# A change to a kernel

A Trainium2 kernel in raw Bass. Each change is traced through the code before it is run; then its result is given, and at the end why.

## The inputs

The reference program's inputs, by name, type and shape:

~~~text
x: float32 [1250, 512]
src: int32 [40000]
dst: int32 [40000]
L0_gnn_Wk: float32 [512, 256]
L0_gnn_bk: float32 [256]
L0_gnn_Wq: float32 [512, 256]
L0_gnn_bq: float32 [256]
L0_gnn_Wv: float32 [512, 256]
L0_gnn_bv: float32 [256]
L0_gnn_Wa: float32 [256, 512]
L0_gnn_ba: float32 [512]
L0_gnn_Wf: float32 [512, 512]
L0_gnn_bf: float32 [512]
L0_mix_Wq: float32 [512, 512]
L0_mix_bq: float32 [512]
L0_mix_Wk: float32 [512, 512]
L0_mix_bk: float32 [512]
L0_mix_Wv: float32 [512, 512]
L0_mix_bv: float32 [512]
L0_mix_Wo: float32 [512, 512]
L0_mix_bo: float32 [512]
L0_ffn_ln1_g: float32 [512]
L0_ffn_ln1_b: float32 [512]
L0_ffn_Wr: float32 [512, 64]
L0_ffn_codebook: float32 [64, 64]
L0_ffn_W1: float32 [64, 512, 256]
L0_ffn_b1: float32 [64, 256]
L0_ffn_W2: float32 [64, 256, 512]
L0_ffn_b2: float32 [64, 512]
L0_ffn_Ws1: float32 [512, 1024]
L0_ffn_bs1: float32 [1024]
L0_ffn_Ws2: float32 [1024, 512]
L0_ffn_bs2: float32 [512]
L0_ffn_ffln_g: float32 [512]
L0_ffn_ffln_b: float32 [512]
L0_ffn_Wf1: float32 [512, 256]
L0_ffn_bf1: float32 [256]
L0_ffn_Wf2: float32 [256, 512]
L0_ffn_bf2: float32 [512]
~~~

## The kernel

This version passes the check below. Parts that the changes do not touch are left out, as marked.

~~~python
from contextlib import ExitStack
import numpy as np
import concourse.bass as bass
from concourse import mybir
F32 = mybir.dt.float32
F32R = mybir.dt.float32r
BF16 = mybir.dt.bfloat16
F16 = mybir.dt.float16
I32 = mybir.dt.int32
U32 = mybir.dt.uint32
ALU = mybir.AluOpType
ACT = mybir.ActivationFunctionType
AX = mybir.AxisListType
N, D, P = 1250, 512, 125
T = N // P
KD = D // 128
EDGES = 40000
EC = EDGES // P
EG = 4
GE = EC // EG
W = 20
NB = 10
CX_DVE = 3
CB = 6
WN = W * NB
SLOTS = 3
HEADS, DK = 8, 32
E, TOPK, DFF, DSH = 64, 2, 256, 1024
R = 64
PAIRS0 = E // 2
NP = 52
NB_MAX = 2 * NP
NOBODY = 1 << 20
CHUNKS = [(0, 500), (500, 500), (1000, 250)]
NQ = 1280
THIRDS = [(0, 416), (416, 416), (832, 418)]
WIDE = 448
SETS = HEADS // 2 * len(THIRDS)
TINY = 1.2e-38
COLS = {}
for _name, _n in (("mbq", 4), ("gbq", 2), ("gbk", 2), ("ba", 4), ("bs1", 8), ("bf1", 2), ("g1", 4),
                  ("b1ln", 4), ("gf", 4), ("bfln", 4)):
    COLS[_name] = (sum(n for _, n in COLS.values()), _n)
NCOLS = sum(n for _, n in COLS.values())
ROWS = {"mbk": 0, "mbv": 1, "mbo": 2, "gbf": 3, "bs2": 4, "bf2": 5, "gbv": 6}
class Turns:
    def __init__(self, *stretches):
        self.place, self.who, self.of = {}, [], []
        for ring, base, plan in stretches:
            first = len(self.who)
            for name, consumers in plan:
                for who in consumers:
                    self.place.setdefault(name, []).append(len(self.who))
                    self.who.append(who)
                    self.of.append((ring, base, first))
    def bank(self, name, i):
        g = self.place[name][i]
        ring, base, first = self.of[g]
        return base + (g - first) % ring
    def before(self, name, i):
        g = self.place[name][i]
        ring, _, first = self.of[g]
        return g - ring if g - ring >= first else None
    def filled(self, name, i):
        return self.place[name][i] + 1
    def read(self, g):
        return self.who[g], self.who[:g + 1].count(self.who[g])
    def group_read(self, name, i):
        return self.read(self.place[name][i])
TURNS = Turns((6, 0, [
# ... lines 71 to 109 left out
RING = 6
YB = 8
NORMS = [(0,), (1,), (2, 3), (4, 5), (6, 7), (8, 9)]
def steps_before():
    after = {"mix_q": [0] * 4 + [1, 2] * 4, "mix_kv": [1, 2, 1, 2, 2, 1, 2, 1, 2, 2] * 2,
             "mix_wo": [2, 1, 2, 1, 2, 1, 2, 1, 2, 2], "gnn_qk": [1] * 12, "gnn_v": [1, 1, 1, 0, 1, 1, 1, 0, 1, 1]}
    table, n = {}, 0
    for name in ("mix_q", "mix_kv", "mix_wo", "gnn_qk", "gnn_v"):
        for i, k in enumerate(after[name]):
            table[name, i] = range(n, n + k)
            n += k
    assert n == GE, n
    return table
STEPS = steps_before()
def parts_beside():
    parts = []
    for c, first in enumerate((8, 8, 12, 16)):
# ... lines 127 to 137 left out
BESIDE = parts_beside()
def at_least(eng, sem, value):
    if not isinstance(value, int) or value > 0:
        eng.wait_ge(sem, value)
def block_kernel(nc, A, out):
    ctx = ExitStack()
    with ctx:
        KB = 1024
        base = nc.sbuf_base + (-nc.sbuf_base) % 64
        def at(name, shape, dt, offset):
            return nc.alloc_sbuf_tensor_at(name, shape, dt, offset=base + int(offset))
        def sem(name):
            return ctx.enter_context(nc.semaphore(name))
        fixed = [0]
        def keep(name, shape, dt):
            size = int(np.prod(shape[1:])) * mybir.dt.size(dt)
            off = fixed[0]
            fixed[0] += size + (-size) % 64
            return at(name, shape, dt, off)
# ... lines 157 to 159 left out
        XR = keep("XR", [P, T, D], F32)
# ... lines 161 to 187 left out
        G = fixed[0]
        def ph(name, shape, dt, kb):
            return at(name, shape, dt, G + kb * KB)
        xs = ph("xs", [P, T, D], F32, 0)
        xn = ph("xn", [P, T, D], F32, 20)
        xnT = ph("xnT", [128, KD, N], F32, 40)
        gW = ph("gW", [128, 3, KD, HEADS * DK], F32, 60)
        mW = ph("mW", [128, 3, KD, D], F32, 72)
        mWo = ph("mWo", [128, KD, D], F32, 72)
        V = ph("V", [P, T, HEADS // 2, 3, DK], F32, 80)
# ... lines 198 to 214 left out
        ends = ph("ends", [P, 2, GE], F32, 104.25)
        key = ph("key", [P, EC], F32, 104.875)
        low = ph("low", [P, EC], F16, 106.125)
        iotaW = ph("iotaW", [P, WN], F16, 106.75)
        iotaL = ph("iotaL", [P, 128, EG], F16, 107.25)
        ohA = ph("ohA", [P, SLOTS, 128, EG], BF16, 108.25)
        ohB = ph("ohB", [P, SLOTS, EG, WN], BF16, 111.25)
        Cx = ph("Cx", [128, NB, N + W], F32, 116)
        C = ph("C", [P, T, NQ], F32, 20)
        aggT = ph("aggT", [128, 2, NQ], F32, 70)
        Kst = ph("Kst", [128, 4, N], F32R, 0)
        Qst = ph("Qst", [128, 4, N + 2], F32R, 96)
        att = ph("att", [P, 3, 2, 420], F32, 116)
        sumsT = ph("sumsT", [128, WIDE], F32, 125.875)
        rden = ph("rden", [128, WIDE], F32, 127.625)
        dens = ph("dens", [128, WIDE // 32], F32, 133.5)
        Wa_s = ph("Wa_s", [128, 2, D], F32, 129.5)
        h1T = ph("h1T", [128, KD, N], F32, 40)
        tf = ph("tf", [P, 2, D], F32, 30)
        W1 = [ph(f"W1_{u}", [128, KD, DFF], F32, 134 + 8 * u) for u in range(4)]
        W2 = [ph(f"W2_{u}", [128, 2, D], F32, 138 + 8 * u) for u in range(4)]
        Wf_s = ph("Wf_s", [128, KD, D], F32, 0)
        yz = ph("yz", [P, T, D], F32, 102)
        HM = ph("HM", [P, T, D], F32, 20)
        hT = ph("hT", [128, KD, N], F32, 60)
# ... lines 240 to 294 left out
        ps = ctx.enter_context(nc.psum_tensor("ps", [128, 8 * 512], F32))
        def bank(b, n, p=128, off=0):
            return ps[0:p, b * 512 + off:b * 512 + off + n]
        def set_of(n):
            i, s = divmod(n, T)
            return i, s, i // 3, *THIRDS[i % 3]
        def scores_of(n, w):
            o = (n % 3) * 1024
            return ps[0:P, o:o + 1024].rearrange("p (j n) -> p j n", j=2)[:, :, 0:w]
        def sums_of(i, p0, n, w):
            return bank(6 + i % 2, w, n + p0)[p0:p0 + n]
        qk_d = nc.dram_tensor("qk_d", [2, 2, 2 * 128, N], F32, kind="Internal").ap()
        z_d = nc.dram_tensor("z_d", [N, D], F32, kind="Internal").ap()
        y_d = nc.dram_tensor("y_d", [N * TOPK, D], F32, kind="Internal").ap()
# ... lines 309 to 324 left out
        feat_q = sem("feat_q")
        qT_made = sem("qT_made")
        tk_made, ek_made, kf_made = sem("tk_made"), sem("ek_made"), sem("kf_made")
        kv_summed, kvb_made = sem("kv_summed"), sem("kvb_made")
        kv_used = sem("kv_used")
        split_made = sem("split_made")
        qk_out = [sem(f"qk_out{i}") for i in range(4)]
        ends_local, ends_made = sem("ends_local"), sem("ends_made")
        cx_zero = sem("cx_zero")
        oh_made, c_sum, c_read = sem("oh_made"), sem("c_sum"), sem("c_read")
        levels_made, cx_made = sem("levels_made"), sem("cx_made")
        s_made, s_exp, att_made, att_used = sem("s_made"), sem("s_exp"), sem("att_made"), sem("att_used")
        head_kept = sem("head_kept")
        st_used = sem("st_used")
        wr_scaled, hT_scaled, hT_scaled2 = sem("wr_scaled"), sem("hT_scaled"), sem("hT_scaled2")
        z_made, z_out = sem("z_made"), sem("z_out")
        gap_made, gap_exp, m_made = sem("gap_made"), sem("gap_exp"), sem("m_made")
        comb_made, slots_made = sem("comb_made"), sem("slots_made")
        blocks_made, base_kept, passed_made, owner_made = sem("blocks_made"), sem("base_kept"), sem("passed_made"), sem("owner_made")
        gat_made = sem("gat_made")
        zg_in = [sem(f"zg_in{u}") for u in range(2)]
        idxg_made, idxs_made = sem("idxg_made"), sem("idxs_made")
        tr_done, tr_read, h_done, h_read = sem("tr_done"), sem("tr_read"), sem("h_done"), sem("h_read")
        x_done, x_read, e_done, e_read = sem("x_done"), sem("x_read"), sem("e_done"), sem("e_read")
        y_out = [sem(f"y_out{u}") for u in range(2)]
# ... lines 350 to 354 left out
        def col(name, i, n=1, p=128):
            o = COLS[name][0] + i
            return cols[0:p, o:o + n]
        def row(name, n=D):
            return rows[0:P, ROWS[name], 0:n]
        PARTS = [(0, 112), (112, P)]
        @blk.sync
        def _(sp):
# ... lines 363 to 382 left out
            for h in range(HEADS):
# ... lines 384 to 388 left out
                for j in range(4):
                    d = h * DK
                    sp.dma_start(Kst[32 * j:32 * j + 32, h % 4, :].bitcast(F32), qk_d[1, j // 2, d:d + DK, :]).then_inc(st_in[h % 4], 16)
                    sp.dma_start(Qst[32 * j:32 * j + 32, h % 4, 0:N].bitcast(F32), qk_d[0, j % 2, d:d + DK, :]).then_inc(st_in[h % 4], 16)
            sp.wait_ge(st_used, 3)
            sp.dma_start(Wf_s[:, :, :], A["Wf"].rearrange("(p k) n -> p k n", k=KD)).then_inc(waf_in, 16)
            sp.wait_ge(att_used, SETS * T)
            sp.dma_start(Ws1_s[:, :, :], A["Ws1"].rearrange("(p k) n -> p k n", k=KD)).then_inc(ws1_in, 16)
            sp.wait_ge(filled, TURNS.filled("gnn_f", 9))
# ... lines 398 to 405 left out
            def owners(g):
                return nc.values_load_multi_w_load_instructions(
                    owner[0:1, 4 * g:4 * g + 4] if isinstance(g, int) else owner[0:1, bass.ds(4 * g, 4)],
                    engines=[mybir.EngineType.SP], min_val=0, max_val=E - 1,
                    skip_runtime_bounds_check_because="an expert's number, held to E - 1 as it is made")[1]
            def first_weights(e, s):
                sp.dma_start(W1[s][:, :, :], A["W1"][bass.ds(e, 1)].rearrange("e (p k) f -> p (e k) f", k=KD)).then_inc(w1_in[s], 16)
            def second_weights(e, s):
                sp.dma_start(W2[s][:, :, :], A["W2"][bass.ds(e, 1)].rearrange("e (p m) n -> p (e m) n", m=2)).then_inc(w2_in[s], 16)
            def group_weights(h):
                e = owners(h + 1)
                for u in range(2):
                    at_least(sp, h_done, 2 * h + u + 1)
                    first_weights(e[2 * u], 2 * u)
                    first_weights(e[2 * u + 1], 2 * u + 1)
                    at_least(sp, e_done, 2 * h + u + 1)
                    second_weights(e[2 * u], 2 * u)
                    second_weights(e[2 * u + 1], 2 * u + 1)
            for h in range(-1, PAIRS0 // 2 - 1):
                group_weights(h)
            H = sp.value_load(last[0:1, 0:1], min_val=PAIRS0 // 2 - 1, max_val=NP // 2 - 1)
# ... lines 427 to 445 left out
        def _(gp):
# ... lines 447 to 463 left out
            nc.gpsimd.partition_all_reduce(ends[:, :, :].rearrange("p a g -> p (a g)"), gm[:, :, :].rearrange("p a g -> p (a g)"),
                                           P, bass.bass_isa.ReduceOp.max)
            gp.drain().then_inc(ends_made, 1)
            gp.wait_ge(act_read, TURNS.group_read("xnT", 8)[1])
            gp.wait_ge(dve_read, TURNS.group_read("xnT", 9)[1])
            nc.gpsimd.memset(vt[:, :, :, 128:129], 1.0)
            gp.drain().then_inc(consts, 1)
            gp.wait_ge(rows_in, 16 * len(ROWS))
            gp.wait_ge(xr_set, T)
            gp.wait_ge(kv_summed, 1)
            for t in range(T):
                nc.gpsimd.tensor_tensor(XR[:, t, :], XR[:, t, :], row("mbo"), ALU.add).then_inc(xr_made, 1)
            for i in range(4):
                gp.wait_ge(split_made, i + 1)
                w, m = i // 2, i % 2
                gp.dma_start(qk_d[w, 0, 128 * m:128 * m + 128, :], qk_hi[:, i % 2, :].bitcast(F32)).then_inc(qk_out[i], 16)
                gp.dma_start(qk_d[w, 1, 128 * m:128 * m + 128, :], qk_lo[:, i % 2, :].bitcast(F32)).then_inc(qk_out[i], 16)
            z_v = z_d.rearrange("(t p) d -> t p d", p=P)
            for t in range(T):
                gp.wait_ge(z_made, t + 1)
                gp.dma_start(z_v[t], yz[:, t, :]).then_inc(z_out, 16)
            nc.gpsimd.iota(iotaE_i[:, :], pattern=[[1, E]], base=0, channel_multiplier=0)
            gp.wait_ge(z_out, 16 * T)
            gp.wait_ge(act_read, TURNS.group_read("hT", 7)[1])
            gp.wait_ge(dve_read, TURNS.group_read("hT", 9)[1])
            nc.gpsimd.iota(toki[:, :, :], pattern=[[1, TOPK], [TOPK * P, T]], base=0, channel_multiplier=TOPK)
            nc.gpsimd.iota(iotaB[:, :], pattern=[[1, NB_MAX]], base=0, channel_multiplier=0,
                           allow_small_or_imprecise_dtypes=True)
            nc.gpsimd.iota(iotaR[:, :], pattern=[[1, 128]], base=0, channel_multiplier=0,
                           allow_small_or_imprecise_dtypes=True)
# ... lines 494 to 513 left out
            def wait_alone(s, value, j):
                gp.wait_ge(s, value)
                nc.gpsimd.tensor_tensor(carry[:, j, :], eps[0:1, :], eps[0:1, :], ALU.add)
            def gather(u, idx):
                gp.indirect_dma_start(out=Zg[:, u, :], out_offset=None, in_=z_d,
                                      in_offset=bass.IndirectOffsetOnAxis(ap=idx, axis=0),
                                      bounds_check=N - 1, oob_is_err=False).then_inc(zg_in[u], 16)
            def scatter(u, idx):
                gp.indirect_dma_start(out=y_d, out_offset=bass.IndirectOffsetOnAxis(ap=idx, axis=0),
                                      in_=eo[:, u, :], in_offset=None,
                                      bounds_check=N * TOPK - 1, oob_is_err=False).then_inc(y_out[u], 16)
# ... lines 525 to 537 left out
            H = gp.value_load(last[0:1, 0:1], min_val=PAIRS0 // 2 - 1, max_val=NP // 2 - 1)
# ... lines 539 to 561 left out
        def _(v):
            V_ = nc.vector
            def reads(name, i):
                v.wait_ge(filled, TURNS.filled(name, i))
            def stats(src, mvt, tiles, made):
                for t in tiles:
                    V_.bn_stats(st[:, t, :], src[:, t, :])
                v.drain()
                for t in tiles:
                    V_.bn_aggr(mvt[:, t, :], st[:, t, :])
                v.drain().then_inc(made, 1)
            def inverse_std(count):
                v.wait_ge(ln_std, count)
                V_.reciprocal(rs[:, :], rs[:, :])
                v.drain()
            def normalise(dst, src, mvt, t):
                return V_.tensor_scalar(dst, src, mvt[:, t, 0:1], rs[:, t:t + 1], ALU.subtract, ALU.mult)
            V_.memset(Cx[:, 0:CX_DVE, :], 0.0)
            def x_stats(i):
                v.wait_ge(x_in[i], 16 * len(PARTS))
                stats(xs, mv, (2 * i, 2 * i + 1), ln_var)
            def x_scales(i):
                v.wait_ge(ln_std, i + 1)
                p = slice(2 * i, 2 * i + 2)
                V_.reciprocal(rs[:, p], rs[:, p])
                v.drain()
                V_.scalar_tensor_tensor(nb[:, p].unsqueeze(2), mv[:, p, 0:1], -1.0, rs[:, p].unsqueeze(2), ALU.mult, ALU.mult)
                V_.tensor_scalar(r1[:, p], rs[:, p], 1.0, None, ALU.add)
                v.drain().then_inc(rs_made, 1)
            def xnT_read(t):
                reads("xnT", t)
                V_.tensor_copy(xnT[:, :, t * P:t * P + P],
                               bank(TURNS.bank("xnT", t), 4 * P).rearrange("p (k n) -> p k n", k=4)).then_inc(dve_read, 1)
            def feature(i):
                c, m = divmod(i, KD)
                o, n = CHUNKS[c]
                v.wait_ge(feat_q, i + 1)
                V_.scalar_tensor_tensor(qT[:, m, o:o + n], eq[:, i % 2, 0:n], 1.0, rq[:, i % 2, 0:n],
                                        ALU.min, ALU.add).then_inc(qT_made, 1)
            for i in range(2):
                x_stats(i)
# ... lines 603 to 645 left out
            def one_hots(s, k):
                V_.tensor_tensor(ohA[:, s, :, :], iotaL[:, :, :], low[:, bass.ds(k, EG)].unsqueeze(1).to_broadcast([P, 128, EG]), ALU.is_equal)
                for j in range(EG):
                    i = V_.tensor_scalar(ohB[:, s, j, :], iotaW[:, :], key[:, bass.ds(k + j, 1)], None, ALU.is_equal)
                i.then_inc(oh_made, 1)
            def add_counts(b, o):
                V_.tensor_tensor(Cx[:, :, bass.ds(o, W)], Cx[:, :, bass.ds(o, W)],
                                 bank(b, WN).rearrange("p (q r) -> p q r", q=NB), ALU.add).then_inc(c_read, 1)
            offsets = []
            def offset(g):
                if g % 8 == 0:
                    offsets.extend(nc.values_load_multi_w_load_instructions(
                        place[0:1, g:g + 8], engines=[mybir.EngineType.DVE], min_val=0, max_val=N,
                        skip_runtime_bounds_check_because="the lowest sender of the group, which is under N")[1])
                return offsets[g]
            def counted_before(name, i, part=slice(None)):
                for g in STEPS[name, i][part]:
                    if g:
                        o = offset(g - 1)
                        v.wait_ge(c_sum, g)
                        if g >= 2:
                            v.wait_ge(c_read, g - 1)
                        add_counts(CB + (g - 1) % 2, o)
                    if g + 2 < GE:
                        one_hots((g + 2) % SLOTS, EG * (g + 2))
# ... lines 671 to 682 left out
            for t in range(T):
# ... lines 684 to 693 left out
                v.wait_ge(ek_made, t + 1)
                V_.scalar_tensor_tensor(kf[:, t % 2, :], ek[:, t % 2, :], 1.0, kf[:, t % 2, :], ALU.min, ALU.add).then_inc(kf_made, 1)
                counted_before("mix_kv", 2 * t + 1, slice(1, None))
            v.wait_ge(kv_summed, 1)
# ... lines 698 to 742 left out
            for t in range(T):
                reads("gnn_v", t)
                V_.tensor_tensor(V[:, t, :, 0:3:2, :], bank(TURNS.bank("gnn_v", t), HEADS * DK, P).rearrange("p (h j d) -> p h j d", j=2, d=DK),
                                 row("gbv", HEADS * DK).rearrange("p (h j d) -> p h j d", j=2, d=DK), ALU.add).then_inc(dve_read, 1)
                counted_before("gnn_v", t)
            o = offset(GE - 1)
# ... lines 749 to 751 left out
            L = v.value_load(levels[0:1, 0:1], min_val=1, max_val=N // W + 1)
            with v.If(L > 1):
                with v.Fori(1, L) as l:
                    v.drain()
                    V_.tensor_scalar(key[:, :], key[:, :], -float(WN), None, ALU.add)
                    V_.tensor_scalar(place_f[:, :], place_f[:, :], float(W), float(N), ALU.add, ALU.min)
                    v.drain()
                    V_.tensor_copy(place[:, :], place_f[:, :])
# ... lines 760 to 764 left out
                        add_counts(CB, o)
                        v.drain()
            v.drain().then_inc(cx_made, 1)
            for u in range(1, 30, 2):
                t, part = divmod(u, 3)
                n = 128 * (4, 4, 2)[part]
                reads("cT", u)
                V_.tensor_copy(C[:, t, 512 * part:512 * part + n], bank(TURNS.bank("cT", u), n, P)).then_inc(dve_read, 1)
            v.drain()
            v.wait_ge(act_read, TURNS.group_read("cT", 28)[1])
            V_.memset(ps[:, 6 * 512:].rearrange("p (b n) -> p b n", b=2)[:, :, THIRDS[2][1]:WIDE], 1.0)
            v.drain()
            def keep_heads(i, step):
                pair, (o, w) = i // 3, THIRDS[i % 3]
                w32 = w + -w % 32
                if step < 2:
                    if step == 0:
                        v.wait_ge(att_used, T * i + T)
                    c = slice(224 * step, (224, w32)[step])
                    V_.transpose(sumsT[:, c], sums_of(i, 0, 128, w32)[:, c])
                elif step == 2:
                    v.drain()
                    V_.tensor_scalar(dens[:, 0:w32 // 32], sumsT[:, 0:w32:32], TINY, None, ALU.add)
                    v.drain()
                    V_.reciprocal(dens[:, 0:w32 // 32], dens[:, 0:w32 // 32])
                elif step < 5:
                    if step == 3:
                        v.drain()
                    c = slice(7 * (step - 3), (7, w32 // 32)[step - 3])
                    V_.transpose(rden[:, 32 * c.start:32 * c.stop].rearrange("p (b q) -> p b q", q=32),
                                 dens[:, c].unsqueeze(2).to_broadcast([128, c.stop - c.start, 32]))
                else:
                    if step == 5:
                        v.drain()
                    j, half = divmod(step - 5, 2)
                    h = 2 * pair + j
                    c = slice(208 * half, (208, w)[half])
                    k = V_.scalar_tensor_tensor(aggT[32 * (h % 4):32 * (h % 4) + 32, h // 4, o + c.start:o + c.stop],
                                                sums_of(i, 96 * j, 32, w)[:, c], 0.0, rden[32 * j + 32:32 * j + 64, c], ALU.max, ALU.mult)
                    if step == 8:
                        k.then_inc(head_kept, 1)
            for n in range(SETS * T):
                i, s, pair, o, w = set_of(n)
                v.wait_ge(s_exp, n + 1)
                if n >= 3:
                    v.wait_ge(att_used, n - 2)
                V_.tensor_tensor(att[:, n % 3, :, 0:w], scores_of(n, w), C[:, s, o:o + w].unsqueeze(1).to_broadcast([P, 2, w]), ALU.mult).then_inc(att_made, 1)
                if i >= 1 and s >= 1:
                    keep_heads(i - 1, s - 1)
            for step in range(9):
                keep_heads(SETS - 1, step)
            def spread(src, mvt, t, made):
                V_.bn_stats(st[:, t, :], src)
                v.drain()
                V_.bn_aggr(mvt[:, t, :], st[:, t, :])
                v.drain().then_inc(made, 1)
            def norm_tile(dst, src, mvt, t, std):
                v.wait_ge(std, t + 1)
                V_.reciprocal(rs[:, t:t + 1], rs[:, t:t + 1])
                v.drain()
                return normalise(dst, src, mvt, t)
            for t in range(T + 1):
                if t < T:
                    reads("gnn_f", t)
                    V_.tensor_tensor(tf[:, t % 2, :], bank(TURNS.bank("gnn_f", t), D, P), row("gbf"), ALU.add).then_inc(dve_read, 1)
                    v.drain()
                    V_.scalar_tensor_tensor(XR[:, t, :], tf[:, t % 2, :], 0.0, XR[:, t, :], ALU.max, ALU.add)
                    v.drain()
                    spread(XR[:, t, :], mv, t, y_var)
# ... lines 834 to 845 left out
            for i in range(2):
# ... lines 847 to 850 left out
                for t in range(5 * i, 5 * i + 5):
                    V_.max(top8[:, t, :], prob[:, t, :])
            v.drain()
            V_.tensor_tensor(sm[:, 2, :].unsqueeze(2), top8[:, :, 1:2], top8[:, :, 0:1], ALU.subtract).then_inc(gap_made, 1)
            for t in range(T):
                V_.max_index(idx8[:, t, :], top8[:, t, :], prob[:, t, :])
# ... lines 857 to 860 left out
            for k, M in ((0, M1), (1, M2)):
                V_.tensor_tensor(M[:, :, :], iotaE[:, :].unsqueeze(1).to_broadcast([P, T, E]),
                                 sm[:, 3 + k, :].unsqueeze(2).to_broadcast([P, T, E]), ALU.is_equal)
            v.drain()
            V_.tensor_tensor(Mb[:, :, :], M1[:, :, :], M2[:, :, :], ALU.add)
# ... lines 866 to 883 left out
            reads("rank", 0)
            V_.tensor_scalar(blkI[:, :], bank(TURNS.bank("rank", 0), P, E), float(R - 1), None, ALU.add).then_inc(dve_read, 1)
            v.drain()
            V_.tensor_single_scalar(blkI[:, :], blkI[:, :], R.bit_length() - 1, ALU.logical_shift_right)
# ... lines 888 to 933 left out
            def shared_sum(t):
                reads("shared", t)
                V_.scalar_tensor_tensor(HM[:, t, :], bank(TURNS.bank("shared", t), D, P), 0.25, row("bs2"), ALU.mult, ALU.add).then_inc(dve_read, 1)
            def rows_turned(p, u):
                v.wait_ge(tr_done, p + 1)
                at_least(v, h_done, p - 1)
                for k in range(KD):
                    i = V_.tensor_scalar(hgT[:, u, k, :], bank(u, 128, 128, k * 128), col("g1", k), col("b1ln", k), ALU.mult, ALU.add)
                i.then_inc(tr_read, 1)
            def hidden_kept(p, u):
                v.wait_ge(h_done, p + 1)
                at_least(v, x_done, p - 1)
                V_.tensor_copy(eh[:, u, :], bank(2, DFF, 128, DFF * u)).then_inc(h_read, 1)
# ... lines 947 to 968 left out
            H = v.value_load(last[0:1, 0:1], min_val=PAIRS0 // 2 - 1, max_val=NP // 2 - 1)
# ... lines 970 to 974 left out
            def output(t):
                reads("f2", t)
                v.wait_ge(xs_made, t + 1)
                if t >= 4:
                    v.wait_ge(out_sent[t % 4], 16 * len(PARTS) * (t // 4))
                V_.tensor_tensor(outS[:, t % 4, :], bank(TURNS.bank("f2", t), D, P), XR[:, t, :], ALU.add).then_inc(dve_read, 1)
            def weighed(tiles, k):
                for t in tiles:
                    if k == 0:
                        v.wait_ge(yt_in[t % YB], 16 * len(PARTS) * (t // YB + 1))
                    i = V_.scalar_tensor_tensor(HM[:, t, :], Yt[:, t % YB, k, :], wtop[:, t, k:k + 1], HM[:, t, :], ALU.mult, ALU.add)
                    if k == 1:
                        i.then_inc(yt_used, 1)
                v.drain()
            def scales(g):
                p = slice(NORMS[g][0], NORMS[g][-1] + 1)
                v.wait_ge(f_std, g + 1)
                V_.reciprocal(rs[:, p], rs[:, p])
                v.drain()
                V_.scalar_tensor_tensor(nb[:, p], mv[:, p, 0], -1.0, rs[:, p], ALU.mult, ALU.mult)
                v.drain().then_inc(rz_made, 1)
# ... lines 996 to 1015 left out
        def _(a):
            S_ = nc.scalar
            def reads(name, i):
                a.wait_ge(filled, TURNS.filled(name, i))
# ... lines 1020 to 1023 left out
            def x_std(i):
                a.wait_ge(ln_var, i + 1)
                S_.activation(rs[:, 2 * i:2 * i + 2].unsqueeze(2), mv[:, 2 * i:2 * i + 2, 1:2], ACT.Sqrt, bias=eps[:, :]).then_inc(ln_std, 1)
            def xnT_read(t):
                reads("xnT", t)
                S_.copy(xnT[:, :, t * P:t * P + P], bank(TURNS.bank("xnT", t), 4 * P).rearrange("p (k n) -> p k n", k=4)).then_inc(act_read, 1)
            def x_norm(i):
                a.wait_ge(rs_made, i + 1)
                for t in (2 * i, 2 * i + 1):
                    S_.activation(xn[:, t, :], xs[:, t, :], ACT.Identity, bias=nb[:, t:t + 1], scale=rs[:, t:t + 1]).then_inc(xn_made, 1)
            def features(i):
                c, m = divmod(i, KD)
                n = CHUNKS[c][1]
                reads("mix_q", i)
                if i >= 2:
                    a.wait_ge(qT_made, i - 1)
                b = bank(TURNS.bank("mix_q", i), n)
                S_.activation(eq[:, i % 2, 0:n], b, ACT.Exp, bias=col("mbq", m))
                S_.activation(rq[:, i % 2, 0:n], b, ACT.Relu, bias=col("mbq", m)).then_inc(act_read, 1)
                a.drain().then_inc(feat_q, 1)
            a.wait_ge(consts, 1)
# ... lines 1045 to 1067 left out
            for t in range(T):
                a.wait_ge(tk_made, t + 1)
                if t >= 2:
                    a.wait_ge(kf_made, t - 1)
                    a.wait_ge(kv_used, t - 1)
                S_.activation(ek[:, t % 2, :], tk[:, t % 2, :], ACT.Exp)
                S_.activation(kf[:, t % 2, :], tk[:, t % 2, :], ACT.Relu).then_inc(ek_made, 1)
            for t in range(T):
                reads("moT", t)
                S_.copy(moT[:, :, t * P:t * P + P], bank(TURNS.bank("moT", t), 4 * P).rearrange("p (k n) -> p k n", k=4)).then_inc(act_read, 1)
            for i in range(4):
                for c, (o, n) in enumerate(CHUNKS):
                    reads("gnn_qk", 3 * i + c)
                    if i >= 2 and c == 0:
                        a.wait_ge(split_made, i - 1)
                    S_.activation(fqk[:, i % 2, o:o + n], bank(TURNS.bank("gnn_qk", 3 * i + c), n), ACT.Identity,
                                  bias=col("gbq" if i < 2 else "gbk", i % 2)).then_inc(act_read, 1)
            for u in range(0, 30, 2):
                t, part = divmod(u, 3)
                n = 128 * (4, 4, 2)[part]
                reads("cT", u)
                S_.copy(C[:, t, 512 * part:512 * part + n], bank(TURNS.bank("cT", u), n, P)).then_inc(act_read, 1)
            for n in range(SETS * T):
                i, s, pair, o, w = set_of(n)
                a.wait_ge(s_made, n + 1)
                b = scores_of(n, w)
                S_.activation(b, b, ACT.Exp, scale=float(DK) ** -0.5).then_inc(s_exp, 1)
            def hidden_agg(c):
                o, n = CHUNKS[c]
                for m in range(KD):
                    i = KD * c + m
                    reads("gnn_a", i)
                    S_.activation(h1T[:, m, o:o + n], bank(TURNS.bank("gnn_a", i), n), ACT.Relu, bias=col("ba", m)).then_inc(act_read, 1)
            hidden_agg(0)
            def std_tile(mvt, t, var, done):
                a.wait_ge(var, t + 1)
                S_.activation(rs[:, t:t + 1], mvt[:, t, 1:2], ACT.Sqrt, bias=eps[:, :]).then_inc(done, 1)
            def both_stds(t):
                a.wait_ge(y_var, t + 1)
                S_.activation(rr[:, t, 0:1], mv[:, t, 1:2], ACT.Sqrt, bias=eps[:, :])
                S_.activation(rr[:, t, 1:2], mv[:, t, 1:2], ACT.Sqrt, bias=eps2[:, :], scale=1.0 + 1e-5).then_inc(y_std, 1)
            def keep_sum(t):
                a.wait_ge(z_made, t + 1)
                S_.activation(XR[:, t, :], XR[:, t, :], ACT.Identity, bias=nb[:, t:t + 1], scale=r1[:, t:t + 1]).then_inc(xy_kept, 1)
            def hT_read(t):
                reads("hT", t)
                S_.copy(hT[:, :, t * P:t * P + P], bank(TURNS.bank("hT", t), KD * P).rearrange("p (k n) -> p k n", k=KD)).then_inc(act_read, 1)
            def rT_read(c):
                o, n = CHUNKS[c]
                reads("rT", c)
                S_.activation(rTs[:, o:o + n], bank(TURNS.bank("rT", c), n, E), ACT.Identity, bias=rb_s[:, :]).then_inc(act_read, 1)
# ... lines 1119 to 1132 left out
            for k in range(KD):
                i = S_.activation(hT[:, k, 0:500], hT[:, k, 0:500], ACT.Identity, bias=col("b1ln", k), scale=col("g1", k))
            i.then_inc(hT_scaled, 1)
            a.wait_ge(gap_made, 1)
            S_.activation(sm[:, 1, :], sm[:, 2, :], ACT.Exp).then_inc(gap_exp, 1)
            def shared_hidden(i):
                c, g = divmod(i, 4)
                if c >= 2 and g == 0:
                    a.wait_ge(filled, TURNS.filled("shared", 2 * c - 3))
                reads("hidden", i)
                for k in range(2):
                    j = S_.activation(hsT[:, c % 2, 2 * g + k, :], bank(TURNS.bank("hidden", i), 250, 128, 250 * k), ACT.Silu, bias=col("bs1", 2 * g + k))
                j.then_inc(act_read, 1)
# ... lines 1146 to 1155 left out
            def hidden_turned(p, u):
                a.wait_ge(x_done, p + 1)
                at_least(a, e_done, p - 1)
                for m in range(2):
                    for j in range(2):
                        i = S_.activation(ehT[:, u, m, R * j:R * j + R], bank(3, R, 128, DFF * u + 128 * m + R * j), ACT.Silu,
                                          bias=b1T[:, m, 2 * p + j:2 * p + j + 1] if isinstance(p, int) else b1T[:, m, bass.ds(2 * p + j, 1)])
                i.then_inc(x_read, 1)
            def result(p, g, u):
                a.wait_ge(e_done, p + 1)
                at_least(a, y_out[u], 16 * g)
                S_.copy(eo[:, u, :], bank(4 + u, D)).then_inc(e_read, 1)
# ... lines 1168 to 1174 left out
            H = a.value_load(last[0:1, 0:1], min_val=PAIRS0 // 2 - 1, max_val=NP // 2 - 1)
# ... lines 1176 to 1182 left out
            def f_read(t):
                reads("fT", t)
                S_.copy(fT[:, :, t * P:t * P + P], bank(TURNS.bank("fT", t), KD * P).rearrange("p (k n) -> p k n", k=KD)).then_inc(act_read, 1)
            def f1_read(c):
                for m in range(2):
                    i = 2 * c + m
                    reads("f1", i)
                    S_.activation(f1T[:, m, 2 * c * P:2 * c * P + 2 * P], bank(TURNS.bank("f1", i), 2 * P), ACT.Silu, bias=bf1F[:, m:m + 1]).then_inc(act_read, 1)
            def table(function, i):
                S_.activation(spare[:, i:i + 1], eps[0:1, :], function)
            def stds(g):
                p = slice(NORMS[g][0], NORMS[g][-1] + 1)
                a.wait_ge(f_var, g + 1)
                S_.activation(rs[:, p], mv[:, p, 1], ACT.Sqrt, bias=eps[:, :]).then_inc(f_std, 1)
            def normed(g):
                a.wait_ge(rz_made, g + 1)
                for t in NORMS[g]:
                    if t >= 4:
                        a.wait_ge(filled, TURNS.filled("fT", t - 4))
                    S_.activation(fz[:, t % 4, :], HM[:, t, :], ACT.Identity, bias=nb[:, t:t + 1], scale=rs[:, t:t + 1]).then_inc(fz_made, 1)
            table(ACT.Sqrt, 1)
            a.wait_ge(f1_folded, 1)
# ... lines 1205 to 1219 left out
        def _(pe):
            MM = nc.tensor.matmul
            def turn(name, i):
                g = TURNS.before(name, i)
                if g is not None:
                    who, count = TURNS.read(g)
                    pe.wait_ge(act_read if who == "act" else dve_read, count)
                return TURNS.bank(name, i)
            def read_by_now(name, i):
                who, count = TURNS.group_read(name, i)
                pe.wait_ge(act_read if who == "act" else dve_read, count)
            def x_transposed(tiles):
                for t in tiles:
                    pe.wait_ge(xn_made, t + 1)
                    b = turn("xnT", t)
                    for k in range(KD):
                        i = nc.tensor.transpose(bank(b, P, 128, k * P), xn[:, t, k:D:KD], ident[0:P, 0:P])
                    i.then_inc(filled, 1)
# ... lines 1238 to 1242 left out
            def counts(s, b):
                for j in range(EG):
                    i = MM(bank(b, WN), ohA[:, s, :, j], ohB[:, s, j, :], start=j == 0, stop=j == EG - 1)
                i.then_inc(c_sum, 1)
            def count_after(name, i):
                for g in STEPS[name, i]:
                    pe.wait_ge(oh_made, g + 1)
                    if g >= 2:
                        pe.wait_ge(c_read, g - 1)
                    counts(g % SLOTS, CB + g % 2)
# ... lines 1253 to 1265 left out
            def sum_kv(t):
                pe.wait_ge(kf_made, t + 1)
                read_by_now("mix_kv", 2 * t + 1)
                for p in range(KD):
                    i = MM(bank(4 + p // 2, 129, 128, (p % 2) * 129), kf[:, t % 2, p * 128:p * 128 + 128], vt[:, t % 2, p, :],
                           start=t == 0 and p % 2 == 0, stop=t == T - 1 and p % 2 == 1, skip_group_check=True)
                i.then_inc(kv_used, 1)
# ... lines 1273 to 1321 left out
            for t in range(T):
                b = turn("gnn_v", t)
                for k in range(KD):
                    i = MM(bank(b, HEADS * DK, P), xnT[:, k, t * P:t * P + P], gW[:, 2, k, :], start=k == 0, stop=k == KD - 1)
                i.then_inc(filled, 1)
                count_after("gnn_v", t)
            pe.wait_ge(levels_made, 1)
            L = pe.value_load(levels[0:1, 0:1], min_val=1, max_val=N // W + 1)
# ... lines 1330 to 1335 left out
            pe.wait_ge(cx_made, 1)
            for u in range(30):
                t, part = divmod(u, 3)
                b = turn("cT", u)
                for j in range((4, 4, 2)[part]):
                    i = nc.tensor.transpose(bank(b, 128, P, 128 * j), Cx[:, 4 * part + j, P * t:P * t + P], ident[:, :])
                i.then_inc(filled, 1)
            for u in range(26, 30):
                read_by_now("cT", u)
            def scores(n):
                i, s, pair, o, w = set_of(n)
                if n >= 3:
                    pe.wait_ge(att_made, n - 2)
                for j in range(2):
                    h = 2 * pair + j
                    if s == 0 and i % 3 == 0:
                        pe.wait_ge(st_in[h % 4], 128 * (h // 4 + 1))
                    k = MM(scores_of(n, w)[:, j, :], Kst[:, h % 4, s * P:s * P + P], Qst[:, h % 4, o:o + w], start=True, stop=True)
                k.then_inc(s_made, 1)
                if s == T - 1 and i % 3 == 2:
                    pe.drain().then_inc(st_used, 1)
            def sums(n):
                i, s, pair, o, w = set_of(n)
                pe.wait_ge(att_made, n + 1)
                if s == 0 and i >= 2:
                    pe.wait_ge(head_kept, i - 1)
                for j in range(2):
                    k = MM(sums_of(i, 64 * j, 64, w), V[:, s, pair, j:j + 2, :], att[:, n % 3, j, 0:w],
                           start=s == 0, stop=s == T - 1, skip_group_check=True)
                k.then_inc(att_used, 1)
            scores(0)
            scores(1)
            for n in range(0, SETS * T, 2):
                for k in (n + 2, n + 3):
                    if k < SETS * T:
                        scores(k)
                sums(n)
                sums(n + 1)
            def z_transposed(tiles):
                for t in tiles:
                    pe.wait_ge(z_made, t + 1)
                    b = turn("hT", t)
                    for k in range(KD):
                        i = nc.tensor.transpose(bank(b, P, 128, k * P), yz[:, t, k:D:KD], ident[0:P, 0:P])
                    i.then_inc(filled, 1)
            pe.wait_ge(head_kept, SETS - 1)
            pe.wait_ge(waf_in, 32)
            for c, (o, n) in enumerate(CHUNKS):
                if c == 1:
                    pe.wait_ge(head_kept, SETS)
                for m in range(KD):
                    b = turn("gnn_a", KD * c + m)
                    for k in range(2):
                        i = MM(bank(b, n), Wa_s[:, k, m:D:KD], aggT[:, k, o:o + n], start=k == 0, stop=k == 1)
                    i.then_inc(filled, 1)
                if c == 2:
# ... lines 1392 to 1400 left out
            def router(c, t):
                o, n = CHUNKS[c]
                read_by_now("hT", t)
                b = turn("rT", c)
                for k in range(KD):
                    i = MM(bank(b, n, E), Wr_s[:, k, :], hT[:, k, o:o + n], start=k == 0, stop=k == KD - 1)
                i.then_inc(filled, 1)
# ... lines 1408 to 1418 left out
            pe.wait_ge(hT_scaled, 1)
            def shared_hidden(i, half):
                c, g = divmod(i, 4)
                if i == 8 and half == 0:
                    pe.wait_ge(hT_scaled2, KD)
                b = turn("hidden", i) if half == 0 else TURNS.bank("hidden", i)
                for k in range(KD):
                    j = MM(bank(b, 250, 128, 250 * half), Ws1_s[:, k, (2 * g + half) * 128:(2 * g + half + 1) * 128],
                           hT[:, k, c * 250:c * 250 + 250], start=k == 0, stop=k == KD - 1)
                if half:
                    j.then_inc(filled, 1)
            def shared_rows(t, third):
                if third == 0:
                    if t == 0:
                        pe.wait_ge(ws2_in, 16)
                    read_by_now("hidden", 4 * (t // 2) + 3)
                    b = turn("shared", t)
                    MM(bank(b, D, P), combT[:, t * P:t * P + P], b2_s[:, :], start=True, stop=False)
                b = TURNS.bank("shared", t)
                for k in ((0, 1), (2, 3, 4), (5, 6, 7))[third]:
                    i = MM(bank(b, D, P), hsT[:, t // 2 % 2, k, (t % 2) * P:(t % 2) * P + P], Ws2_s[:, k, :], start=False, stop=k == DSH // 128 - 1)
                if third == 2:
                    i.then_inc(filled, 1)
            def whole_hidden(i):
                for half in range(2):
                    shared_hidden(i, half)
# ... lines 1445 to 1494 left out
            def transposes(p, g, u):
                pe.wait_ge(zg_in[u], 16 * g + 16)
                at_least(pe, tr_read, p - 1)
                for k in range(KD):
                    i = nc.tensor.transpose(bank(u, 128, 128, k * 128), Zg[:, u, k:D:KD], ident[:, :])
                i.then_inc(tr_done, 1)
            def hidden(p, g, u):
                pe.wait_ge(tr_read, p + 1)
                at_least(pe, h_read, p - 1)
                for j in range(2):
                    pe.wait_ge(w1_in[2 * u + j], 16 * g + 16)
                for k in range(KD):
                    for j in range(2):
                        i = MM(bank(2, DFF, 128, DFF * u)[R * j:R * j + R], hgT[:, u, k, R * j:R * j + R], W1[2 * u + j][:, k, :],
                               start=k == 0, stop=k == KD - 1, skip_group_check=True)
                i.then_inc(h_done, 1)
            def hidden_transposes(p, u):
                pe.wait_ge(h_read, p + 1)
                at_least(pe, x_read, p - 1)
                for m in range(2):
                    i = nc.tensor.transpose(bank(3, 128, 128, DFF * u + 128 * m), eh[:, u, m:DFF:2], ident[:, :])
                i.then_inc(x_done, 1)
            def result(p, g, u):
                pe.wait_ge(x_read, p + 1)
                at_least(pe, e_read, p - 1)
                for j in range(2):
                    pe.wait_ge(w2_in[2 * u + j], 16 * g + 16)
                for m in range(2):
                    for j in range(2):
                        i = MM(bank(4 + u, D)[R * j:R * j + R], ehT[:, u, m, R * j:R * j + R], W2[2 * u + j][:, m, :],
                               start=m == 0, stop=m == 1, skip_group_check=True)
                i.then_inc(e_done, 1)
# ... lines 1527 to 1538 left out
            H = pe.value_load(last[0:1, 0:1], min_val=PAIRS0 // 2 - 1, max_val=NP // 2 - 1)
# ... lines 1540 to 1557 left out
            def f_transposed(c):
                for t in (2 * c, 2 * c + 1):
                    pe.wait_ge(fz_made, t + 1)
                    b = turn("fT", t)
                    for k in range(KD):
                        i = nc.tensor.transpose(bank(b, P, 128, k * P), fz[:, t % 4, k:D:KD], ident[0:P, 0:P])
                    i.then_inc(filled, 1)
            def f1(c):
                read_by_now("fT", 2 * c + 1)
                for m in range(2):
                    b = turn("f1", 2 * c + m)
                    for k in range(KD):
                        i = MM(bank(b, 2 * P), Wf1_s[:, k, m:DFF:2], fT[:, k, 2 * c * P:2 * c * P + 2 * P], start=k == 0, stop=k == KD - 1)
                    i.then_inc(filled, 1)
            def f2(c):
                read_by_now("f1", 2 * c + 1)
                for t in (2 * c, 2 * c + 1):
                    b = turn("f2", t)
                    for k in range(2):
                        i = MM(bank(b, D, P), f1T[:, k, t * P:t * P + P], Wf2_s[:, k, :], start=k == 0, stop=k == 1)
                    i.then_inc(filled, 1)
# ... lines 1579 to 1590 left out
def kernel(**inputs):
# ... lines 1592 to 1594 left out
    def pk(a, k):
        return a.reshape(128, k)
    def kp(a):
        return a.reshape(-1, 128).T
# ... lines 1599 to 1615 left out
    A = {k[3:]: nc.dram_tensor(k, a.shape, mybir.dt.from_np(a.dtype), kind="ExternalInput").ap() for k, a in arrays.items()}
    out = nc.dram_tensor("out_dram", (N, D), F32, kind="ExternalOutput").ap()
# ... lines 1618 to 1621 left out
~~~

## The check

Each version is built for the chip and then run in the instruction-level simulator with its race detector on. The run must end, and the outputs must be finite and agree with the reference within bounds. A version can fail by a data race, a semaphore race, a deadlock, NaN or inf, wrong values, a read of memory that it has not written, or a refusal by the build. The simulator fills memory that was never written with NaN and refuses most reads of bytes that still belong to an earlier tile.

## Change 1, to the kernel above

~~~diff
--- before.py
+++ after.py
@@ -36,6 +36,7 @@
 THIRDS = [(0, 416), (416, 416), (832, 418)]
 WIDE = 448
 SETS = HEADS // 2 * len(THIRDS)
+EB, AB, GP = 4, 5, 3
 TINY = 1.2e-38
 COLS = {}
 for _name, _n in (("mbq", 4), ("gbq", 2), ("gbk", 2), ("ba", 4), ("bs1", 8), ("bf1", 2), ("g1", 4),
@@ -224,7 +225,9 @@
         aggT = ph("aggT", [128, 2, NQ], F32, 70)
         Kst = ph("Kst", [128, 4, N], F32R, 0)
         Qst = ph("Qst", [128, 4, N + 2], F32R, 96)
-        att = ph("att", [P, 3, 2, 420], F32, 116)
+        att = ph("att", [P, AB, 2, 420], F32, 134)
+        es = ph("es", [P, EB, 2, 420], F32, 150.5)
+        numS = ph("numS", [128, 2, WIDE], F32, 116)
         sumsT = ph("sumsT", [128, WIDE], F32, 125.875)
         rden = ph("rden", [128, WIDE], F32, 127.625)
         dens = ph("dens", [128, WIDE // 32], F32, 133.5)
@@ -334,7 +337,7 @@
         oh_made, c_sum, c_read = sem("oh_made"), sem("c_sum"), sem("c_read")
         levels_made, cx_made = sem("levels_made"), sem("cx_made")
         s_made, s_exp, att_made, att_used = sem("s_made"), sem("s_exp"), sem("att_made"), sem("att_used")
-        head_kept = sem("head_kept")
+        head_kept, num_kept, den_read, den_made = sem("head_kept"), sem("num_kept"), sem("den_read"), sem("den_made")
         st_used = sem("st_used")
         wr_scaled, hT_scaled, hT_scaled2 = sem("wr_scaled"), sem("hT_scaled"), sem("hT_scaled2")
         z_made, z_out = sem("z_made"), sem("z_out")
@@ -478,6 +481,15 @@
                 w, m = i // 2, i % 2
                 gp.dma_start(qk_d[w, 0, 128 * m:128 * m + 128, :], qk_hi[:, i % 2, :].bitcast(F32)).then_inc(qk_out[i], 16)
                 gp.dma_start(qk_d[w, 1, 128 * m:128 * m + 128, :], qk_lo[:, i % 2, :].bitcast(F32)).then_inc(qk_out[i], 16)
+            for i in range(SETS):
+                o, w = THIRDS[i % 3]
+                gp.wait_ge(num_kept, 2 * i + 2)
+                gp.wait_ge(den_made, i + 1)
+                for j in range(2):
+                    h = 2 * (i // 3) + j
+                    nc.gpsimd.tensor_tensor(aggT[32 * (h % 4):32 * (h % 4) + 32, h // 4, o:o + w],
+                                            numS[32 * j + 32:32 * j + 64, i % 2, 0:w], rden[32 * j + 32:32 * j + 64, 0:w], ALU.mult)
+                gp.drain().then_inc(head_kept, 1)
             z_v = z_d.rearrange("(t p) d -> t p d", p=P)
             for t in range(T):
                 gp.wait_ge(z_made, t + 1)
@@ -774,45 +786,40 @@
             v.wait_ge(act_read, TURNS.group_read("cT", 28)[1])
             V_.memset(ps[:, 6 * 512:].rearrange("p (b n) -> p b n", b=2)[:, :, THIRDS[2][1]:WIDE], 1.0)
             v.drain()
-            def keep_heads(i, step):
+            def invert(i, step):
                 pair, (o, w) = i // 3, THIRDS[i % 3]
                 w32 = w + -w % 32
                 if step < 2:
                     if step == 0:
                         v.wait_ge(att_used, T * i + T)
                     c = slice(224 * step, (224, w32)[step])
-                    V_.transpose(sumsT[:, c], sums_of(i, 0, 128, w32)[:, c])
+                    k = V_.transpose(sumsT[:, c], sums_of(i, 0, 128, w32)[:, c])
+                    if step == 1:
+                        k.then_inc(den_read, 1)
                 elif step == 2:
                     v.drain()
                     V_.tensor_scalar(dens[:, 0:w32 // 32], sumsT[:, 0:w32:32], TINY, None, ALU.add)
                     v.drain()
                     V_.reciprocal(dens[:, 0:w32 // 32], dens[:, 0:w32 // 32])
-                elif step < 5:
+                else:
                     if step == 3:
                         v.drain()
+                        at_least(v, head_kept, i)
                     c = slice(7 * (step - 3), (7, w32 // 32)[step - 3])
-                    V_.transpose(rden[:, 32 * c.start:32 * c.stop].rearrange("p (b q) -> p b q", q=32),
-                                 dens[:, c].unsqueeze(2).to_broadcast([128, c.stop - c.start, 32]))
-                else:
-                    if step == 5:
-                        v.drain()
-                    j, half = divmod(step - 5, 2)
-                    h = 2 * pair + j
-                    c = slice(208 * half, (208, w)[half])
-                    k = V_.scalar_tensor_tensor(aggT[32 * (h % 4):32 * (h % 4) + 32, h // 4, o + c.start:o + c.stop],
-                                                sums_of(i, 96 * j, 32, w)[:, c], 0.0, rden[32 * j + 32:32 * j + 64, c], ALU.max, ALU.mult)
-                    if step == 8:
-                        k.then_inc(head_kept, 1)
+                    k = V_.transpose(rden[:, 32 * c.start:32 * c.stop].rearrange("p (b q) -> p b q", q=32),
+                                     dens[:, c].unsqueeze(2).to_broadcast([128, c.stop - c.start, 32]))
+                    if step == 4:
+                        k.then_inc(den_made, 1)
             for n in range(SETS * T):
                 i, s, pair, o, w = set_of(n)
                 v.wait_ge(s_exp, n + 1)
-                if n >= 3:
-                    v.wait_ge(att_used, n - 2)
-                V_.tensor_tensor(att[:, n % 3, :, 0:w], scores_of(n, w), C[:, s, o:o + w].unsqueeze(1).to_broadcast([P, 2, w]), ALU.mult).then_inc(att_made, 1)
-                if i >= 1 and s >= 1:
-                    keep_heads(i - 1, s - 1)
-            for step in range(9):
-                keep_heads(SETS - 1, step)
+                if n >= AB:
+                    v.wait_ge(att_used, n - AB + 1)
+                V_.tensor_tensor(att[:, n % AB, :, 0:w], es[:, n % EB, :, 0:w], C[:, s, o:o + w].unsqueeze(1).to_broadcast([P, 2, w]), ALU.mult).then_inc(att_made, 1)
+                if i >= 1 and 4 <= s < 9:
+                    invert(i - 1, s - 4)
+            for step in range(5):
+                invert(SETS - 1, step)
             def spread(src, mvt, t, made):
                 V_.bn_stats(st[:, t, :], src)
                 v.drain()
@@ -1087,11 +1094,22 @@
                 n = 128 * (4, 4, 2)[part]
                 reads("cT", u)
                 S_.copy(C[:, t, 512 * part:512 * part + n], bank(TURNS.bank("cT", u), n, P)).then_inc(act_read, 1)
+            def keep_sums(i, j):
+                o, w = THIRDS[i % 3]
+                if j == 0:
+                    a.wait_ge(den_read, i + 1)
+                    at_least(a, head_kept, i - 1)
+                S_.activation(numS[32 * j + 32:32 * j + 64, i % 2, 0:w], sums_of(i, 96 * j, 32, w), ACT.Relu).then_inc(num_kept, 1)
             for n in range(SETS * T):
                 i, s, pair, o, w = set_of(n)
                 a.wait_ge(s_made, n + 1)
-                b = scores_of(n, w)
-                S_.activation(b, b, ACT.Exp, scale=float(DK) ** -0.5).then_inc(s_exp, 1)
+                if n >= EB:
+                    a.wait_ge(att_made, n - EB + 1)
+                S_.activation(es[:, n % EB, :, 0:w], scores_of(n, w), ACT.Exp, scale=float(DK) ** -0.5).then_inc(s_exp, 1)
+                if i >= 1 and s >= 8:
+                    keep_sums(i - 1, s - 8)
+            for j in range(2):
+                keep_sums(SETS - 1, j)
             def hidden_agg(c):
                 o, n = CHUNKS[c]
                 for m in range(KD):
@@ -1345,7 +1363,7 @@
             def scores(n):
                 i, s, pair, o, w = set_of(n)
                 if n >= 3:
-                    pe.wait_ge(att_made, n - 2)
+                    pe.wait_ge(s_exp, n - 2)
                 for j in range(2):
                     h = 2 * pair + j
                     if s == 0 and i % 3 == 0:
@@ -1358,19 +1376,19 @@
                 i, s, pair, o, w = set_of(n)
                 pe.wait_ge(att_made, n + 1)
                 if s == 0 and i >= 2:
-                    pe.wait_ge(head_kept, i - 1)
+                    pe.wait_ge(num_kept, 2 * (i - 1))
+                    pe.wait_ge(den_read, i - 1)
                 for j in range(2):
-                    k = MM(sums_of(i, 64 * j, 64, w), V[:, s, pair, j:j + 2, :], att[:, n % 3, j, 0:w],
+                    k = MM(sums_of(i, 64 * j, 64, w), V[:, s, pair, j:j + 2, :], att[:, n % AB, j, 0:w],
                            start=s == 0, stop=s == T - 1, skip_group_check=True)
                 k.then_inc(att_used, 1)
-            scores(0)
-            scores(1)
-            for n in range(0, SETS * T, 2):
-                for k in (n + 2, n + 3):
-                    if k < SETS * T:
-                        scores(k)
-                sums(n)
-                sums(n + 1)
+            for n in range(GP):
+                scores(n)
+            for first in range(0, SETS * T, GP):
+                for n in range(first + GP, min(first + 2 * GP, SETS * T)):
+                    scores(n)
+                for n in range(first, first + GP):
+                    sums(n)
             def z_transposed(tiles):
                 for t in tiles:
                     pe.wait_ge(z_made, t + 1)
~~~

### Trace

1. Hunks in order.
- Constants `EB, AB, GP = 4, 5, 3`.
- `att` moves from KB 116 to 134 with 5 slots; new `es` [125,4,2,420] at 150.5; new `numS` [128,2,448] at 116.
- New semaphores `num_kept`, `den_read`, `den_made`.
- GpSimd: new loop writes `aggT` from `numS` and `rden`, then increments `head_kept`.
- Vector: `keep_heads` becomes `invert`, steps 5 to 8 removed; the product reads `es` and writes `att`, ring of 5.
- Scalar: Exp writes `es`; `keep_sums` copies banks 6/7 through Relu into `numS`.
- PE `scores` waits on `s_exp`; `sums` waits on `num_kept` and `den_read`; issue in groups of 3.

2. Space and aliases. `att` takes 5·2·420·4 = 16800 B, from 137216 to 154016; `es` starts at 154112 and takes 13440 B, ending at 167552 (163.6 KB). `W1[3]` and `W2[3]` already reach 166 KB, so the top does not grow. `numS` is 3584 B, 116 to 119.5 KB, below `sumsT` at 125.875. `dens` ends at 133.5 KB + 56 B and `Wa_s` at 133.5 KB, both below 134.
- `Cx` spans 116 to 165.6 KB. Does `es(0)` overwrite it while the cT transposes read it? Exp 0 waits `s_made >= 1`, and `scores(0)` follows `read_by_now("cT", u)` for u = 26..29, whose readers waited on `filled`. Closed, and with it `att` and `numS`, which are written later still.
- `W1`/`W2` now overlap `att` and `es`. SP passes `wait_ge(att_used, SETS * T)` before `group_weights`. 120 means the last `sums` finished, which followed `att_made` 120 and so the last `es` read.
- Tensors in the omitted lines 198 to 214 and 240 to 294 cannot be placed. `numS` and `rden` are now read by GpSimd later than `att_used` = 120, and the targets of `Ws1_s` and similar loads are not printed.

3. Cycle in the main loop? PE order: scores 0-2; scores 3,4,5, sums 0,1,2; scores 6,7,8, sums 3,4,5; and so on. Group `first` = f issues scores up to f+5, which needs Exp f+2 (`s_exp >= f+3`). Exp f+2 needs `att_made >= f-1`, so att f-2, which needs `att_used >= f-6`, from the earlier group. Sums f+2 needs att f+2, which needs `att_used >= f-2`, sums f-3, earlier group. For f = 0: scores 5 needs Exp 2, no `att_made` wait since 2 < 4. Last group f = 117: no scores, sums 117 to 119. No cycle in these rings.

4. Ring reuse. Score slot n%3: scores n waits Exp n-3, now the only reader; the old wait on `att_made` is rightly gone, as Vector no longer reads those banks. `es` slot n%4: Exp 4 waits `att_made >= 1`, att 0 read slot 0. `att` slot n%5: att 5 waits `att_used >= 1`. Each matches.

5. Cross-set waits, with i = 1 handling set 0.
- Vector `invert(0,0)` comes after att 14 and waits `att_used >= 10`. Att 14 itself waited `att_used >= 10`. Sums 9 is in group 9, after scores 12-14; scores 14 needs Exp 11, which needs att 7. Met.
- `den_read` = 1 after att 15, which needs Exp 15 and sums 10. Scores 15 is in group 12, after sums 9-11. Met.
- Scalar `keep_sums(0,0)` after Exp 18 waits `den_read >= 1`; independent of Exp 19. `keep_sums(0,1)` after Exp 19 makes `num_kept` 2.
- PE sums 20 (group 18: scores 21-23, sums 18-20) waits `num_kept >= 2`. Scores 23 needs Exp 20, which on Scalar follows `keep_sums(0,1)`; Exp 19 needs scores 19 (group 15) and att 15. No cycle.
- `den_made` = 1 after att 18 (step 4), needing Exp 18, issued before `keep_sums(0,0)`. GpSimd set 0 waits `num_kept >= 2`, `den_made >= 1`, giving `head_kept` 1.
- Vector step 3 for set 1 comes after att 27 and waits `head_kept >= 1`; Scalar `keep_sums(2,0)` waits `head_kept >= 1` for slot 0. Both available.
- Tail: `invert(11)` waits `att_used >= 120`, step 3 `head_kept >= 11`; GpSimd set 10 needs `num_kept` 22, given after Exp 119. `keep_sums(11)` gives 24; `head_kept` ends at 12, as PE's waits for 11 and 12 expect.

6. PSUM banks 6/7. Set i uses bank 6 + i%2. PE writes of set i end at `att_used` 10i+10; Vector transposes then; Scalar reads only after `den_read >= i+1`, attached to the second transpose. The first transpose has no increment, but Vector's queue is strict FIFO per the Trainium skill, "PSUM — Partial Sum Buffer", and a later drain or increment covers it as the old `head_kept` did its reads. PE rewrites the bank for set i+2 after `num_kept >= 2(i+1)` and `den_read >= i+1`. Could Vector's transposes of set i+2 meet Scalar's reads of set i? They follow sums of i+2, which waited `num_kept`. In the tail, PE's `gnn_a` starts at `head_kept >= 11`, as before, while set 11's bank 7 may still be read; the bank plan is omitted and the exposure equals the old count.

7. SBUF scratch. `sumsT` rewritten at step 0 of set i+1; its reader in step 2 is followed by a drain. `dens` rewritten in step 2 after `v.drain()`, covering the step 3-4 reads. `rden` rewrite waits `head_kept >= i`, raised by `gp.drain()` after GpSimd's reads. `numS` rows 32:96, columns 0:w, are written by both `keep_sums` calls before the read. `rden` covers w32 = 416 or 448 columns, at least w.

8. Operand legality. GpSimd touches only SBUF. Both inputs start at partition 32j+32; the output starts at 32(h%4): for h = 0, input 32, output 0. The Trainium skill, "GPSIMD Engine Reference", says each core works on its own 16 partitions for `tensor_tensor`, which raises the question of a shifted output. It states no refusal of a differing output start partition; the start-partition check it names elsewhere concerns inputs, and those agree. The step stays partly open. Scalar reads PSUM partitions 0:32 and 96:128, writing 32:64 and 64:96; 32 partitions on quadrant boundaries. The two GpSimd instructions write disjoint rows and read nothing from each other.

9. Values. Old: max(sum,0)·rden; new: Relu then multiply, same rows. Identical. `aggT` (70 KB up) is written after GpSimd's waits on `num_kept` and `den_made`, which follow the sums on PE, so earlier aliases stay ordered. GpSimd's `z_v` loop comes after and depends on `gnn_a`, which needs these sets; the loop's predecessors wait only on `split_made`.

10. Forecast. No certain fault appears in the printed lines. The possible ones, in order met: a build refusal of the partition-shifted GpSimd product, then a race from an unseen alias over `numS` or `es`. The riskiest visible access is the PE rewrite of bank 6/7, closed by `pe.wait_ge(num_kept, 2 * (i - 1))` with `den_read`. A pass is expected.

Verdict before the run: it passes the check (chance of passing: 66 in 100).

### Result

The version passed the check. It also gave the right result on a Trainium2 chip.

## Why change 1 passed

A near version failed with a data race:

~~~text
PsumBankConflict: PSUM bank conflict (core 0): DVE READ(ps) and the earlier Activation READ(ps) both use PSUM bank 6, partitions 0-31, and nothing orders them: the earlier instruction is Activation instruction #122 and engine DVE is only synchronized with Activation instructions through #121.
Prior Instruction I-4790 : ACT Activation wait:S[att_used]>=10 out=[dt.float32@numS_117_set+28672:[[896, 32], [1, 416]]] in=[dt.float32@ps_set+3072:[[4096, 32], [1, 416]], 0, 1, 0] func=ActivationFunctionType.Relu  update:S[num_kept]++1
[cut]
~~~

From that version to this one:

~~~diff
--- before.py
+++ after.py
@@ -817,6 +817,6 @@
                     v.wait_ge(att_used, n - AB + 1)
                 V_.tensor_tensor(att[:, n % AB, :, 0:w], es[:, n % EB, :, 0:w], C[:, s, o:o + w].unsqueeze(1).to_broadcast([P, 2, w]), ALU.mult).then_inc(att_made, 1)
-                if i >= 1 and 3 <= s < 8:
-                    invert(i - 1, s - 3)
+                if i >= 1 and 4 <= s < 9:
+                    invert(i - 1, s - 4)
             for step in range(5):
                 invert(SETS - 1, step)
@@ -1098,5 +1098,5 @@
                 o, w = THIRDS[i % 3]
                 if j == 0:
-                    a.wait_ge(att_used, T * i + T)
+                    a.wait_ge(den_read, i + 1)
                     at_least(a, head_kept, i - 1)
                 S_.activation(numS[32 * j + 32:32 * j + 64, i % 2, 0:w], sums_of(i, 96 * j, 32, w), ACT.Relu).then_inc(num_kept, 1)
@@ -1107,6 +1107,6 @@
                     a.wait_ge(att_made, n - EB + 1)
                 S_.activation(es[:, n % EB, :, 0:w], scores_of(n, w), ACT.Exp, scale=float(DK) ** -0.5).then_inc(s_exp, 1)
-                if i >= 1 and s in (3, 5):
-                    keep_sums(i - 1, (s - 3) // 2)
+                if i >= 1 and s >= 8:
+                    keep_sums(i - 1, s - 8)
             for j in range(2):
                 keep_sums(SETS - 1, j)
~~~

The tightest place is the sums bank, `bank(6 + i % 2, ...)`. Change 1 gives it two readers on different engines: Vector's transposes in `invert` and Scalar's Relu in `keep_sums`. The deciding rule comes from the Trainium skill, "PSUM — Partial Sum Buffer": two engines on one bank and 32-partition quadrant at once collide, reads against reads included. The message applies the same rule.

The line that holds is `a.wait_ge(den_read, i + 1)`. `den_read` rises on the step-1 transpose, Vector's last read of that bank for set i, so Scalar reads only afterwards.

The near version had `a.wait_ge(att_used, T * i + T)` there, which orders Scalar after the matmuls only. Its message matches set 0, j = 0: I-4790 is the Relu with `att_used>=10`, 416 columns, partitions 0-31, offset 3072 = 6·512. The DVE read is the step-0 transpose of `invert(0, ...)`, which waits on the same count: Vector reaches it at n = 13 after `v.wait_ge(s_exp, n + 1)`, which covers the Exp just before that Relu (#121) and no later Scalar instruction.

The other two hunks move the calls to s = 4..8 and s = 8, 9. By the trace they keep the new wait free of a cycle; each alone is not run. In the kernel before the change only Vector read the sums in these banks, so no such wait was needed. The chip run also gave the right result.

The trace in hindsight. The forecast was right. Step 6 decided it: it placed Scalar's read after `den_read >= i+1`. No step that decides the verdict is false. Step 9 is loose where it says that the loop's predecessors wait only on `split_made`: the printed GpSimd lines before it also wait on `act_read`, `dve_read`, `rows_in`, `xr_set` and `kv_summed`, which leaves its conclusion as it is.

Step 10 named the PE rewrite of banks 6/7 as the riskiest access. The near version shows the Scalar-against-Vector read pair breaking, which step 6 closed without stating the read-against-read rule.

Step 2 (aliases over `numS`, `rden` and `es`) and the `gnn_a` tail in step 6 rested on left-out lines; the race detector reported nothing there. Step 8's doubt about the partition-shifted GpSimd product is settled: the build accepted it and the chip gave the right result.

To carry over. When a change adds a second engine that reads a PSUM bank another engine already reads, check for a wait between the two readers. A shared wait on the matmul's semaphore orders each after the writer but not against each other.
